# A change to a kernel

A Trainium2 kernel in raw Bass. Each change is traced through the code before it is run; then its result is given, and at the end why.

## The inputs

From the reference program:

~~~python
kernel_name = 'mk_adj_preln_d1_adj_1024_ce7db2'
_drawn_inputs = setup_inputs
def setup_inputs(seed: int = 0):
    np.random.seed(seed)
    _w = jnp.asarray
    def _rec_inputs():
        import jax
        import jax.numpy as jnp
        _gk = jax.random.key(seed)
        x = -0.0003929 + 0.9999 * jax.random.normal(jax.random.fold_in(_gk, 1), (32, 512, 1024), jnp.float32)
        _w = (1.0 + jnp.arange(512, dtype=jnp.float32)) ** -0.5
        _w = _w / _w.mean()
        _pij = jnp.clip(0.0078125 * _w[:, None] * _w[None, :], 0.0, 1.0)
        _a = jax.random.uniform(jax.random.fold_in(_gk, 2), (512, 512)) < _pij
        _a = jnp.logical_or(_a, jnp.swapaxes(_a, -1, -2))
        _a = jnp.logical_or(_a, jnp.eye(512, dtype=bool))
        _af = _a.astype(jnp.float32)
        _af = _af * jax.random.uniform(jax.random.fold_in(_gk, 3), (512, 512), jnp.float32, 0.05, 0.198159)
        adj = _af
        return x, adj
    x, adj = _rec_inputs()
    def _L0_gnn_setup():
        import jax, jax.numpy as jnp
        import numpy as np
        NEG_SLOPE = 0.01
        key = jax.random.key(seed)
        k1, k2, k3, k4, k5 = jax.random.split(key, 5)
        B, C, N, O = (32, 512, 1024, 512)
        x = jax.random.normal(k1, (B, C, N), dtype=jnp.float32)
        wq = jax.random.normal(k2, (C,), dtype=jnp.float32) * (1.0 / np.sqrt(C))
        wk = jax.random.normal(k3, (C,), dtype=jnp.float32) * (1.0 / np.sqrt(C))
        wm = jax.random.normal(k4, (O, C), dtype=jnp.float32) * (1.0 / np.sqrt(C))
        bm = jax.random.normal(k5, (O,), dtype=jnp.float32) * 0.01
        return {'x': x, 'wq': wq, 'wk': wk, 'wm': wm, 'bm': bm}
    _L0_gnn_all = _L0_gnn_setup()
    _L0_gnn_in = {k: v for k, v in _L0_gnn_all.items() if k in ('wq', 'wk', 'bm', )}
    del _L0_gnn_all
    return {
        "x": x,
        "adj": adj,
        "L0_gnn_wq": _L0_gnn_in["wq"],
        "L0_gnn_wk": _L0_gnn_in["wk"],
        "L0_gnn_bm": _L0_gnn_in["bm"],
    }
def setup_inputs(seed=0):
    import zlib
    import numpy as np
    out = dict(_drawn_inputs(seed))
    spreads = {}
    factors = {'L0_gnn_wq': 8.0, 'L0_gnn_wk': 8.0, 'L0_gnn_bm': 6.631}
    for name, (base, spread) in spreads.items():
        noise = np.random.default_rng([zlib.crc32(name.encode()), seed]).standard_normal(out[name].shape)
        drawn = base * np.exp(spread * noise) if base else spread * noise
        out[name] = jnp.asarray(drawn.astype(out[name].dtype))
    for name, factor in factors.items():
        out[name] = (out[name] * factor).astype(out[name].dtype)
    return out
~~~

## The kernel

This version passes the check below. Parts that the changes do not touch are left out, as marked.

~~~python
from contextlib import ExitStack
import concourse.bass as bass
from concourse import mybir
F32 = mybir.dt.float32
F16 = mybir.dt.float16
I32 = mybir.dt.int32
ALU = mybir.AluOpType
ACT = mybir.ActivationFunctionType
AX = mybir.AxisListType
P = 128
H_SCALE = 2.0 ** 10
P_SCALE = 2.0 ** 15
V_BITS = 2.0 ** 9
# ... lines 14 to 16 left out
NEWTON = 3
RATIO_CAP = 80.0
def gnn_layer(nc, x, adj, wq, wk, bm, out):
    B, C, N = x.shape
    O = adj.shape[0]
    CT, NT, OT = C // P, N // P, O // P
    HALF = N // 2
    U = 2 * OT
    G = 2 * NT
    RING = 3
    MIX = 4
    assert C == O == 512 and HALF == 512 and B % 2 == 0 and B >= 8
    PAIRS = B // 2 - 1
    with ExitStack() as ctx:
        def sb(name, shape, dt=F32):
            return ctx.enter_context(nc.sbuf_tensor(name, shape, dt))
        def bank(name):
            return ctx.enter_context(nc.psum_tensor(name, [P, 512], F32))
        def sem(name):
            return ctx.enter_context(nc.semaphore(name))
        xs = sb("xs", [P, CT, N])
# ... lines 38 to 45 stand in the diff
        den_row = sb("den_row", [P, 2, N])
        den_out = sb("den_out", [P, N])
        y = sb("y", [P, 2, HALF])
        res = sb("res", [P, U, HALF])
        wmT_hi = sb("wmT_hi", [P, CT, O], F16)
        wmT_lo = sb("wmT_lo", [P, CT, O], F16)
        wm_nat = sb("wm_nat", [P, OT, C])
        wqk = sb("wqk", [P, CT, 4], F16)
        ident = sb("ident", [P, P])
        bias_o = sb("bias_o", [P, OT])
# ... lines 56 to 61 stand in the diff
        rows = sb("rows", [P, OT + 2])
        pow2 = sb("pow2", [P, OT + 2])
        inv2 = sb("inv2", [P, OT + 2])
        stats = sb("stats", [P, CT, 2, 6])
        moments = sb("moments", [P, CT, 2])
        var_eps = sb("var_eps", [P, CT])
# ... lines 68 to 70 left out
        ln_scale = sb("ln_scale", [P, 2, CT])
        ln_shift = sb("ln_shift", [P, 2, CT])
# ... lines 73 to 79 left out
        den_part = sb("den_part", [P, 2, NT])
        den = sb("den", [P, NT])
        ab_col = sb("ab_col", [P, 2, NT])
        den_dram = nc.dram_tensor("den_rows", (2, P, NT), F32, kind="Internal").ap()
        ab_dram = nc.dram_tensor("ab_rows", (2, NT, P), F32, kind="Internal").ap()
        mix = [bank(f"mix{i}") for i in range(MIX)]
# ... lines 86 to 97 stand in the diff
        s_su = sem("scaling_chain")
        s_wqk = sem("wqk_ready")
        s_wm = sem("wm_scaled")
        s_wt = sem("wmT_transposed")
        s_wh = sem("wmT_hi_ready")
        s_wl = sem("wmT_lo_ready")
        s_ln = sem("ln_chain")
        s_hhi = sem("h_hi_ready")
        s_h32 = sem("h32_ready")
        s_hlo = sem("h_split")
        s_qk = sem("qk_done")
        s_qc = sem("q_chain")
        s_qmT = sem("qmax_spread")
        s_exp = sem("exponentials")
        s_dw = sem("den_rows_written")
        s_dr = sem("den_rows_loaded")
# ... lines 114 to 119 stand in the diff
        s_plo = sem("p_lo_ready")
        s_v = sem("v_psum_done")
        s_vhi = sem("v_hi_ready")
        s_vlo = [sem(f"v_split_{i}") for i in range(2)]
        s_acc = sem("unit_accumulated")
        s_y = [sem(f"relu_done_{i}") for i in range(2)]
        s_add = sem("unit_finished")
        s_st = [sem(f"stored_{k}") for k in range(U)]
# ... lines 128 to 133 stand in the diff
            if not (isinstance(value, int) and value <= 0):
                eng.wait_ge(semaphore, value)
        first, second = (0, 0), (0, 1)
        LN_OPS = 3 + 3 * NEWTON + 2 + 1
        Q_OPS = 9
        DEN_PARTS = 2
        DEN_LEN = N // DEN_PARTS
        D_OPS = NT * DEN_PARTS + 3
# ... lines 142 to 151 stand in the diff
            def load_residual(b, k):
                wait(sp, s_st[k], cnt(b, 16, 0))
                sp.dma_start(res[:, k, :], tile_of(x, b, k)).then_inc(s_xr[k], 16)
            def store(b, k):
                sp.wait_ge(s_add, cnt(b, U, k + 1))
                sp.dma_start(tile_of(out, b, k), res[:, k, :]).then_inc(s_st[k], 16)
            def write_den_rows(b):
                sp.wait_ge(s_exp, cnt(b, 2, 1))
                with nc.allow_non_contiguous_dma(reason="8 floats per partition and row"):
                    sp.dma_start(den_dram.rearrange("r p t -> p r t"), cols[:, b[1], 0:2, :]).then_inc(s_dw, 16)
            def load_den_rows(b):
                sp.wait_ge(s_dw, cnt(b, 16, 16))
                sp.dma_start(den_row[:, :, :].rearrange("p r n -> p (r n)"),
                             den_dram.rearrange("r p t -> (r p t)").partition_broadcast(P)).then_inc(s_dr, 16)
            def write_ab_rows(b):
                sp.wait_ge(s_dn, cnt(b, D_OPS, D_OPS))
# ... lines 168 to 195 stand in the diff
                store(b, 0)
                for k in range(1, U):
                    store(b, k)
                    if one:
                        load_residual(nxt(b), k - 1)
                        if k == 3:
                            write_ab_rows(nxt(b))
                        if k == 4:
                            load_ab_rows(nxt(b))
                    if three and k == 6:
                        for c in range(CT):
                            load_x(nxt(b, 3), c)
                if one:
                    load_residual(nxt(b), U - 1)
                if two:
                    write_den_rows(nxt(b, 2))
                    load_den_rows(nxt(b, 2))
            period((0, 0), True, True, True)
            period((0, 1), True, True, True)
            with sp.Fori(1, PAIRS - 1) as i:
                period((i, 0), True, True, True)
                period((i, 1), True, True, True)
            period((PAIRS - 1, 0), True, True, True)
            period((PAIRS - 1, 1), True, True, False)
            period((PAIRS, 0), True, False, False)
            period((PAIRS, 1), False, False, False)
            for k in range(U):
                sp.wait_ge(s_st[k], 16 * B)
        @block.tensor
# ... lines 225 to 236 stand in the diff
                    for ct in range(CT):
                        for part, hp in enumerate((h_hi, h_lo)):
                            mm = pe.matmul(qk_ps[:, nt, :], hp[:, b[1], ct, nt * P:(nt + 1) * P], wqk[:, ct, :],
                                           start=(ct == 0 and part == 0), stop=(ct == CT - 1 and part == 1))
                mm.then_inc(s_qk, 1)
            def spread_qmax(b):
# ... lines 243 to 250 stand in the diff
                for ct in range(CT):
                    hi, lo = h_hi[:, b[1], ct, nodes], h_lo[:, b[1], ct, nodes]
                    pe.matmul(ps[:, :], hi, wmT_hi[:, ct, :], start=(ct == 0), stop=False)
# ... lines 254 to 286 stand in the diff
            spread_qmax(first)
            pe.wait_ge(s_wl, CT)
# ... lines 289 to 295 stand in the diff
                period((i, 0), True, True)
                period((i, 1), True, True)
            period((PAIRS, 0), True, False)
# ... lines 299 to 306 stand in the diff
                act.wait_ge(s_w, 16)
                for ot in range(OT):
                    act.activation(scrap_wm[:, ot, :], wm_nat[:, ot, :], ACT.Abs,
                                   accum_out=rows[:, ot:ot + 1]).then_inc(s_abs, 1)
            def weights_upper():
# ... lines 312 to 327 stand in the diff
                act.activation(cols[:, b[1], 2, :], logs[:, 2, :], ACT.Exp, scale=1.0 - LEAK).then_inc(s_exp, 1)
            def leak(b, t):
                hf, nt = divmod(t, NT)
                if t == 0:
                    act.wait_ge(s_ar, cnt(b, 16, 16))
                    act.wait_ge(s_exp, cnt(b, 2, 1))
                wait(act, s_plo, cnt(b, G, t - RING + 1 if t >= RING else 0))
                act.activation(ring[t % RING][:, :], ab_row[:, 1, hf * HALF:(hf + 1) * HALF], ACT.Copy,
                               scale=cols[:, b[1], 1, nt:nt + 1]).then_inc(s_lk, 1)
            def p_upper(b, t):
                hf, nt = divmod(t, NT)
                act.wait_ge(s_p, cnt(b, G, t + 1))
                if nt == 0:
                    wait(act, s_acc, cnt(b, U, OT * (hf + 1) - U))
# ... lines 342 to 348 stand in the diff
                act.wait_ge(s_acc, cnt(b, U, k + 1))
# ... lines 350 to 365 stand in the diff
                for nt in range(NT):
                    p_upper(b, NT + nt)
                    if nt < NT - 2:
                        leak(b, NT + nt + 2)
                    if nt == 2:
                        relu(b, 0)
                    if nt == 4:
                        relu(b, 1)
                    if nt == 6:
                        relu(b, 2)
                relu(b, 3)
# ... lines 377 to 409 stand in the diff
                period((i, 0), True, True)
                period((i, 1), True, True)
            period((PAIRS, 0), True, False)
            period((PAIRS, 1), False, False)
        @block.vector
        def _(dve):
            def scaled_weights():
                n = [0]
                def link(ins):
                    n[0] += 1
# ... lines 420 to 425 stand in the diff
                link(dve.reciprocal(inv2[:, :], pow2[:, :]))
                for i in range(2):
                    dve.tensor_scalar(wqk_col[:, i, :], wqk_col[:, i, :], inv2[:, OT + i:OT + i + 1], Q_BITS,
                                      ALU.mult, ALU.mult).then_inc(s_su, 1)
                dve.tensor_scalar(unscale_o[:, :], pow2[:, 0:OT], 1.0 / (V_BITS * P_SCALE), None,
                                  ALU.mult).then_inc(s_su, 1)
                dve.tensor_scalar(unscale_q[:, :], pow2[:, OT:OT + 2], 1.0 / (Q_BITS * H_SCALE), None,
                                  ALU.mult).then_inc(s_su, 1)
                n[0] += 4
                dve.wait_ge(s_su, n[0])
                hi = wqk[:, :, :].rearrange("p t (i s) -> p s i t", s=2)
                link(dve.tensor_copy(hi[:, 0], wqk_col[:, :, :]))
                dve.tensor_tensor(hi[:, 1], wqk_col[:, :, :], hi[:, 0], ALU.subtract).then_inc(s_wqk, 1)
            def weights_lower():
                for ct in range(CT):
                    dve.wait_ge(s_wh, ct + 1)
# ... lines 442 to 450 stand in the diff
                n = [1]
                def link(ins):
                    ins.then_inc(s_ln, 1)
                    n[0] += 1
                    dve.wait_ge(s_ln, cnt(b, LN_OPS, n[0]))
                dve.wait_ge(s_ln, cnt(b, LN_OPS, 1))
                dve.memset(half_y2[:, :], 0.0)
                for ct in range(CT):
                    ins = dve.bn_aggr(moments[:, ct, :], stats[:, ct, :, :].rearrange("p s j -> p (s j)"))
                link(ins)
                link(dve.tensor_scalar(var_eps[:, :], moments[:, :, 1], EPS, None, ALU.add))
                link(dve.tensor_scalar(rstd[:, :].bitcast(I32), var_eps[:, :].bitcast(I32), -0.5, float(0x5F3759DF),
                                       ALU.mult, ALU.add))
                for _ in range(NEWTON):
                    link(dve.scalar_tensor_tensor(out=half_y2[:, :], in0=rstd[:, :], scalar=-0.5, in1=rstd[:, :],
                                                  op0=ALU.mult, op1=ALU.mult))
                    link(dve.tensor_tensor(t_y[:, :], half_y2[:, :], var_eps[:, :], ALU.mult))
                    link(dve.scalar_tensor_tensor(out=rstd[:, :], in0=t_y[:, :], scalar=1.5, in1=rstd[:, :],
                                                  op0=ALU.add, op1=ALU.mult))
                link(dve.tensor_scalar(ln_scale[:, b[1], :], rstd[:, :], H_SCALE, None, ALU.mult))
# ... lines 471 to 476 stand in the diff
                dve.tensor_tensor(h_lo[:, b[1], ct, :], h32[:, ct % 2, :], h_hi[:, b[1], ct, :],
                                  ALU.subtract).then_inc(s_hlo, 1)
            def q_link(b, n, ins):
                ins.then_inc(s_qc, 1)
                dve.wait_ge(s_qc, cnt(b, Q_OPS, n))
            def q_head(b):
                dve.wait_ge(s_qk, cnt(b, 1, 1))
                q_link(b, 1, dve.tensor_copy(qk4[:, :, :], qk_ps))
                parts = qk4[:, :, :].rearrange("p t (i s) -> p s i t", s=2)
                q_link(b, 2, dve.tensor_tensor(qs[:, :, :], parts[:, 0], parts[:, 1], ALU.add))
                for i in range(2):
                    q_link(b, 3 + i, dve.tensor_scalar(qk[:, i, :], qs[:, i, :], unscale_q[:, i:i + 1], None,
                                                       ALU.mult))
                dve.tensor_reduce(qmax_p[:, :], qk[:, 0, :], AX.X, ALU.max).then_inc(s_qc, 1)
            def q_tail(b):
                dve.wait_ge(s_qmT, cnt(b, 1, 1))
                q_link(b, 6, dve.tensor_reduce(qmax[:, :], qmax_ps, AX.X, ALU.max))
                dve.tensor_scalar(logs[:, 0, :], qk[:, 0, :], qmax[:, 0:1], None, ALU.subtract).then_inc(s_qc, 1)
                dve.tensor_scalar(logs[:, 1, :], qk[:, 0, :], qmax[:, 0:1], LEAK, ALU.subtract,
                                  ALU.mult).then_inc(s_qc, 1)
                dve.tensor_scalar(logs[:, 2, :], qk[:, 1, :], qmax[:, 0:1], RATIO_CAP, ALU.add,
                                  ALU.min).then_inc(s_qc, 1)
            def denominator(b, nt):
                if nt == 0:
                    dve.wait_ge(s_exp, cnt(b, 2, 2))
                    dve.wait_ge(s_dr, cnt(b, 16, 16))
                for part in range(DEN_PARTS):
                    done = nt * DEN_PARTS + part
                    nodes = slice(part * DEN_LEN, (part + 1) * DEN_LEN)
                    if done >= DEN_PARTS:
                        dve.wait_ge(s_dn, cnt(b, D_OPS, done + 1 - DEN_PARTS))
                    dve.scalar_tensor_tensor(out=den_out[:, nodes], in0=den_row[:, 0, nodes],
                                             scalar=cols[:, b[1], 2, nt:nt + 1], in1=den_row[:, 1, nodes],
                                             op0=ALU.mult, op1=ALU.max,
                                             accum_out=den_part[:, part, nt:nt + 1]).then_inc(s_dn, 1)
            def row_scales(b):
                dve.wait_ge(s_dn, cnt(b, D_OPS, NT * DEN_PARTS))
                dve.tensor_tensor(den[:, :], den_part[:, 0, :], den_part[:, 1, :], ALU.add).then_inc(s_dn, 1)
                dve.wait_ge(s_dn, cnt(b, D_OPS, D_OPS - 2))
                dve.reciprocal(ab_col[:, 1, :], den[:, :]).then_inc(s_dn, 1)
                dve.wait_ge(s_dn, cnt(b, D_OPS, D_OPS - 1))
                dve.tensor_tensor(ab_col[:, 0, :], cols[:, b[1], 2, :], ab_col[:, 1, :], ALU.mult).then_inc(s_dn, 1)
            def weight(b, t):
                hf, nt = divmod(t, NT)
                if t == 0:
                    dve.wait_ge(s_ar, cnt(b, 16, 16))
                    dve.wait_ge(s_exp, cnt(b, 2, 1))
                dve.wait_ge(s_lk, cnt(b, G, t + 1))
                dve.scalar_tensor_tensor(out=ring[t % RING][:, :], in0=ab_row[:, 0, hf * HALF:(hf + 1) * HALF],
                                         scalar=cols[:, b[1], 0, nt:nt + 1], in1=ring[t % RING][:, :],
                                         op0=ALU.mult, op1=ALU.max).then_inc(s_p, 1)
            def p_lower(b, t):
                hf, nt = divmod(t, NT)
                dve.wait_ge(s_phi, cnt(b, G, t + 1))
                dve.scalar_tensor_tensor(out=p_lo[:, hf, nt, :], in0=ring[t % RING][:, :], scalar=P_SCALE,
# ... lines 532 to 608 stand in the diff
            pool.wait_ge(s_id, 1)
            pool.affine_select(out=ident[:, :], in_=ident[:, :], compare_op=ALU.is_equal, fill=0.0, base=0,
# ... lines 611 to 619 stand in the diff
                pool.tensor_tensor(res[:, k, :], res[:, k, :], y[:, k % 2, :], ALU.add).then_inc(s_add, 1)
            def period(b):
                for k in range(U):
                    finish(b, k)
            period((0, 0))
            period((0, 1))
            with pool.Fori(1, PAIRS) as i:
                period((i, 0))
                period((i, 1))
            period((PAIRS, 0))
            period((PAIRS, 1))
_INS = ["x", "adj", "L0_gnn_wq", "L0_gnn_wk", "L0_gnn_bm"]
# ... lines 632 to 647 left out
~~~

## The check

Each version is built for the chip and then run in the instruction-level simulator with its race detector on. The run must end, and the outputs must be finite and agree with the reference within bounds. A version can fail by a data race, a semaphore race, a deadlock, NaN or inf, wrong values, a read of memory that it has not written, or a refusal by the build. The simulator fills memory that was never written with NaN and refuses most reads of bytes that still belong to an earlier tile.

## Change 1, to the kernel above

~~~diff
--- before.py
+++ after.py
@@ -38,8 +38,8 @@
         h_hi = sb("h_hi", [P, 2, CT, N], F16)
         h_lo = sb("h_lo", [P, 2, CT, N], F16)
         h32 = sb("h32", [P, 2, N])
-        v_hi = sb("v_hi", [P, NT, O], F16)
-        v_lo = sb("v_lo", [P, NT, O], F16)
+        v_hi = sb("v_hi", [P, 2, NT, O], F16)
+        v_lo = sb("v_lo", [P, 2, NT, O], F16)
         p_hi = sb("p_hi", [P, 2, NT, HALF], F16)
         p_lo = sb("p_lo", [P, 2, NT, HALF], F16)
         ab_row = sb("ab_row", [P, 2, N])
@@ -56,6 +56,7 @@
         unscale_o = sb("unscale_o", [P, OT])
         unscale_q = sb("unscale_q", [P, 2])
         wqk_row = den_out[:, :].rearrange("p (i c) -> p i c", i=2)
+        x_second = res[:, :, :].rearrange("p (c h) n -> p c (h n)", h=2)
         scrap_wm = den_row[:, :, :].rearrange("p r (h c) -> p (r h) c", h=2)
         scrap_wqk = y
         wqk_col = sb("wqk_col", [P, 2, CT])
@@ -86,12 +87,15 @@
         ring = [bank(f"p_ring{i}") for i in range(RING)]
         small = bank("small")
         wmT_ps = mix
-        assert CT == 4
+        first_rows = ring + [small]
+        assert CT == 4 and NT == 8
         qk_ps = small[:, 0:4 * NT].rearrange("p (t j) -> p t j", j=4)
         qmax_ps = small[:, 128:256]
-        s_wv = sem("wq_wk_bm_loaded")
+        s_wr = sem("wq_wk_rows_loaded")
+        s_wv = sem("wq_wk_bm_columns_loaded")
         s_w = sem("wm_loaded")
         s_x = [sem(f"x_loaded_{c}") for c in range(CT)]
+        s_x1 = [sem(f"x1_loaded_{c}") for c in range(CT)]
         s_xr = [sem(f"x_residual_loaded_{k}") for k in range(U)]
         s_id = sem("identity_ready")
         s_abs = sem("abs_sums")
@@ -114,6 +118,7 @@
         s_dn = sem("denominator_chain")
         s_aw = sem("ab_rows_written")
         s_ar = sem("ab_rows_loaded")
+        s_a1 = sem("first_ab_rows_spread")
         s_lk = sem("leak_ready")
         s_p = sem("weight_ready")
         s_phi = sem("p_hi_ready")
@@ -128,6 +133,8 @@
         def nxt(b, by=1):
             j = b[1] + by
             return (b[0] + j // 2, j % 2)
+        def at(b, batch):
+            return isinstance(b[0], int) and b == batch
         def cnt(b, per, n):
             return b[0] * (2 * per) + (b[1] * per + n)
         def wait(eng, semaphore, value):
@@ -142,10 +149,11 @@
         block = ctx.enter_context(nc.Block())
         @block.sync
         def _(sp):
+            def channels(b, c):
+                return x[b[0] * 2 + b[1], c * P:(c + 1) * P, :]
             def load_x(b, c):
                 wait(sp, s_h32, cnt(b, CT, c + 1 - CT))
-                src = x[b[0] * 2 + b[1], c * P:(c + 1) * P, :]
-                sp.dma_start(xs[:, c, :], src).then_inc(s_x[c], 16)
+                sp.dma_start(xs[:, c, :], channels(b, c)).then_inc(s_x[c], 16)
             def tile_of(tensor, b, k):
                 hf, ot = divmod(k, OT)
                 return tensor[b[0] * 2 + b[1], ot * P:(ot + 1) * P, hf * HALF:(hf + 1) * HALF]
@@ -168,28 +176,21 @@
                 with nc.allow_non_contiguous_dma(reason="2048 floats into node order"):
                     sp.dma_start(ab_dram.rearrange("r t p -> p r t"), ab_col[:, :, :]).then_inc(s_aw, 16)
             def load_ab_rows(b):
-                sp.wait_ge(s_aw, cnt(b, 16, 16))
+                sp.wait_ge(s_aw, cnt(b, 16, 0))
                 sp.dma_start(ab_row[:, :, :].rearrange("p r n -> p (r n)"),
                              ab_dram.rearrange("r t p -> (r t p)").partition_broadcast(P)).then_inc(s_ar, 16)
             for c in range(CT):
-                load_x(first, c)
-            for i, w in enumerate((wq, wk)):
-                sp.dma_start(wqk_row[:, i, :], w.partition_broadcast(P)).then_inc(s_wv, 16)
-                with nc.allow_non_contiguous_dma(reason="512 weights, once"):
-                    sp.dma_start(wqk_col[:, i, :], w.rearrange("(t p) -> p t", p=P)).then_inc(s_wv, 16)
-            with nc.allow_non_contiguous_dma(reason="512 biases, once"):
-                sp.dma_start(bias_o[:, :], bm.rearrange("(t p) -> p t", p=P)).then_inc(s_wv, 16)
-            sp.dma_start(wm_nat[:, :, :], adj.rearrange("(t p) c -> p t c", p=P)).then_inc(s_w, 16)
+                sp.dma_start(xs[:, c, :], channels(first, c)).then_inc(s_x[c], 16)
+            sp.wait_ge(s_w, 16)
             for c in range(CT):
-                load_x(second, c)
+                sp.dma_start(x_second[:, c, :], channels(second, c)).then_inc(s_x1[c], 16)
             write_den_rows(first)
             load_den_rows(first)
+            for c in range(CT):
+                sp.dma_start(xs[:, c, :], channels((1, 0), c)).then_inc(s_x[c], 16)
             for k in range(U):
+                sp.wait_ge(s_h32, CT + k // 2 + 1)
                 load_residual(first, k)
-            write_ab_rows(first)
-            load_ab_rows(first)
-            for c in range(CT):
-                load_x((1, 0), c)
             write_den_rows(second)
             load_den_rows(second)
             def period(b, one, two, three):
@@ -225,12 +226,13 @@
         def _(pe):
             def transposed_weights():
                 pe.wait_ge(s_id, 2)
-                pe.wait_ge(s_wm, 1)
-                for ct in range(CT):
-                    for ot in range(OT):
+                for ot in range(OT):
+                    pe.wait_ge(s_wm, ot + 1)
+                    for ct in range(CT):
                         mm = pe.transpose(wmT_ps[ct][:, ot * P:(ot + 1) * P],
                                           wm_nat[:, ot, ct * P:(ct + 1) * P], ident[:, :])
-                    mm.then_inc(s_wt, 1)
+                        if ot == OT - 1:
+                            mm.then_inc(s_wt, 1)
             def project_qk(b):
                 pe.wait_ge(s_hlo, cnt(b, CT, CT))
                 for nt in range(NT):
@@ -243,8 +245,10 @@
                 pe.wait_ge(s_qc, cnt(b, Q_OPS, 5))
                 pe.transpose(qmax_ps, qmax_p[:, 0:1].to_broadcast([P, P]), ident[:, :]).then_inc(s_qmT, 1)
             def v_tile(b, nt):
-                if nt < MIX:
-                    wait(pe, s_y[nt % 2], cnt(b, U // 2, (nt + MIX) // 2 + 1 - U // 2))
+                if nt < MIX and at(b, second):
+                    pe.wait_ge(s_vlo[nt % 2], (nt + MIX) // 2 + 1)
+                elif nt < MIX:
+                    wait(pe, s_y[nt % 2], cnt(b, U // 2, (nt + MIX) // 2 + 1 - U))
                 else:
                     pe.wait_ge(s_vlo[nt % 2], cnt(b, NT // 2, (nt - MIX) // 2 + 1))
                 ps, nodes = mix[nt % MIX], slice(nt * P, (nt + 1) * P)
@@ -254,33 +258,44 @@
                     pe.matmul(ps[:, :], hi, wmT_lo[:, ct, :], start=False, stop=False)
                     mm = pe.matmul(ps[:, :], lo, wmT_hi[:, ct, :], start=False, stop=(ct == CT - 1))
                 mm.then_inc(s_v, 1)
-            def unit(b, k):
+            def unit(b, k, one):
                 hf, ot = divmod(k, OT)
-                if k < MIX:
-                    pe.wait_ge(s_vlo[k % 2], cnt(b, NT // 2, (k + MIX) // 2 + 1))
+                if k >= MIX:
+                    pe.wait_ge(s_y[k % 2], cnt(b, U // 2, (k - MIX) // 2 + 1))
+                elif one:
+                    pe.wait_ge(s_vlo[k % 2], cnt(nxt(b), NT // 2, (k + MIX) // 2 + 1))
                 else:
-                    pe.wait_ge(s_y[k % 2], cnt(b, U // 2, (k - MIX) // 2 + 1))
+                    pe.wait_ge(s_y[k % 2], cnt(b, U // 2, (k + MIX) // 2 + 1 - U // 2))
                 ps, chans = mix[k % MIX], slice(ot * P, (ot + 1) * P)
                 for nt in range(NT):
-                    if k == 0:
-                        pe.wait_ge(s_vlo[nt % 2], cnt(b, NT // 2, nt // 2 + 1))
+                    if k == 0 and nt < 2:
+                        pe.wait_ge(s_vlo[nt], cnt(b, NT // 2, NT // 2))
                     if ot == 0:
                         pe.wait_ge(s_plo, cnt(b, G, NT * hf + nt + 1))
-                    pe.matmul(ps[:, :], v_hi[:, nt, chans], p_hi[:, hf, nt, :], start=(nt == 0), stop=False)
-                    pe.matmul(ps[:, :], v_hi[:, nt, chans], p_lo[:, hf, nt, :], start=False, stop=False)
-                    mm = pe.matmul(ps[:, :], v_lo[:, nt, chans], p_hi[:, hf, nt, :],
+                    pe.matmul(ps[:, :], v_hi[:, b[1], nt, chans], p_hi[:, hf, nt, :], start=(nt == 0), stop=False)
+                    pe.matmul(ps[:, :], v_hi[:, b[1], nt, chans], p_lo[:, hf, nt, :], start=False, stop=False)
+                    mm = pe.matmul(ps[:, :], v_lo[:, b[1], nt, chans], p_hi[:, hf, nt, :],
                                    start=False, stop=(nt == NT - 1))
                 mm.then_inc(s_acc, 1)
+            def spread_first_ab():
+                pe.wait_ge(s_dn, D_OPS)
+                for r in range(2):
+                    for t in range(NT):
+                        mm = pe.transpose(first_rows[2 * r + t // 4][:, (t % 4) * P:(t % 4 + 1) * P],
+                                          ab_col[:, r, t:t + 1].to_broadcast([P, P]), ident[:, :])
+                mm.then_inc(s_a1, 1)
+            def v_phase(b):
+                for nt in range(NT):
+                    if nt == 1:
+                        project_qk(b)
+                    if nt == 4:
+                        spread_qmax(b)
+                    v_tile(b, nt)
             def period(b, one, two):
                 for k in range(U):
-                    unit(b, k)
-                if one:
-                    for nt in range(NT):
-                        if two and nt == 2:
-                            project_qk(nxt(b, 2))
-                        if two and nt == 5:
-                            spread_qmax(nxt(b, 2))
-                        v_tile(nxt(b), nt)
+                    unit(b, k, one)
+                if two:
+                    v_phase(nxt(b, 2))
             transposed_weights()
             pe.wait_ge(s_wqk, 1)
             project_qk(first)
@@ -289,7 +304,12 @@
             for nt in range(NT):
                 v_tile(first, nt)
             project_qk(second)
-            spread_qmax(second)
+            for nt in range(NT):
+                if nt == 1:
+                    spread_qmax(second)
+                if nt == 5:
+                    spread_first_ab()
+                v_tile(second, nt)
             period((0, 0), True, True)
             period((0, 1), True, True)
             with pe.Fori(1, PAIRS) as i:
@@ -299,8 +319,16 @@
             period((PAIRS, 1), False, False)
         @block.scalar
         def _(act):
+            def load_weights():
+                for i, w in enumerate((wq, wk)):
+                    act.dma_start(wqk_row[:, i, :], w.partition_broadcast(P)).then_inc(s_wr, 16)
+                act.dma_start(wm_nat[:, :, :], adj.rearrange("(t p) c -> p t c", p=P)).then_inc(s_w, 16)
+                with nc.allow_non_contiguous_dma(reason="512 weights and biases, once"):
+                    for i, w in enumerate((wq, wk)):
+                        act.dma_start(wqk_col[:, i, :], w.rearrange("(t p) -> p t", p=P)).then_inc(s_wv, 16)
+                    act.dma_start(bias_o[:, :], bm.rearrange("(t p) -> p t", p=P)).then_inc(s_wv, 16)
             def absolute_sums():
-                act.wait_ge(s_wv, 16 * 5)
+                act.wait_ge(s_wr, 16 * 2)
                 for i in range(2):
                     act.activation(scrap_wqk[:, i, :], wqk_row[:, i, :], ACT.Abs,
                                    accum_out=rows[:, OT + i:OT + i + 1]).then_inc(s_abs, 1)
@@ -312,16 +340,23 @@
                 for ct in range(CT):
                     act.wait_ge(s_wt, ct + 1)
                     act.activation(wmT_hi[:, ct, :], wmT_ps[ct][:, :], ACT.Copy).then_inc(s_wh, 1)
-            def normalise(b, ct):
+            def h_upper(b, ct):
                 if ct == 0:
                     act.wait_ge(s_ln, cnt(b, LN_OPS, LN_OPS))
                     wait(act, s_v, cnt(b, NT, -NT))
-                shift, scale = ln_shift[:, b[1], ct:ct + 1], ln_scale[:, b[1], ct:ct + 1]
-                act.activation(h_hi[:, b[1], ct, :], xs[:, ct, :], ACT.Relu, bias=shift,
-                               scale=scale).then_inc(s_hhi, 1)
+                src = x_second if at(b, second) else xs
+                act.activation(h_hi[:, b[1], ct, :], src[:, ct, :], ACT.Relu, bias=ln_shift[:, b[1], ct:ct + 1],
+                               scale=ln_scale[:, b[1], ct:ct + 1]).then_inc(s_hhi, 1)
+            def normalise(b, ct):
+                h_upper(b, ct)
                 wait(act, s_hlo, cnt(b, CT, ct - 1))
-                act.activation(h32[:, ct % 2, :], xs[:, ct, :], ACT.Relu, bias=shift,
-                               scale=scale).then_inc(s_h32, 1)
+                src = x_second if at(b, second) else xs
+                act.activation(h32[:, ct % 2, :], src[:, ct, :], ACT.Relu, bias=ln_shift[:, b[1], ct:ct + 1],
+                               scale=ln_scale[:, b[1], ct:ct + 1]).then_inc(s_h32, 1)
+            def copy_first_a(hf):
+                act.wait_ge(s_a1, 1)
+                act.activation(ab_row[:, 0, hf * HALF:(hf + 1) * HALF], first_rows[hf][:, :],
+                               ACT.Copy).then_inc(s_ar, 4)
             def exponentials(b):
                 act.wait_ge(s_qc, cnt(b, Q_OPS, Q_OPS))
                 act.activation(cols[:, b[1], 0:2, :], logs[:, 0:2, :], ACT.Exp).then_inc(s_exp, 1)
@@ -342,7 +377,7 @@
                 act.activation(p_hi[:, hf, nt, :], ring[t % RING][:, :], ACT.Copy, scale=P_SCALE).then_inc(s_phi, 1)
             def v_upper(b, nt):
                 act.wait_ge(s_v, cnt(b, NT, nt + 1))
-                act.activation(v_hi[:, nt, :], mix[nt % MIX][:, :], ACT.Copy,
+                act.activation(v_hi[:, b[1], nt, :], mix[nt % MIX][:, :], ACT.Copy,
                                scale=1.0 / H_SCALE).then_inc(s_vhi, 1)
             def relu(b, k):
                 hf, ot = divmod(k, OT)
@@ -350,16 +385,17 @@
                 wait(act, s_add, cnt(b, U, k - 1))
                 act.activation(y[:, k % 2, :], mix[k % MIX][:, :], ACT.Relu, bias=bias_o[:, ot:ot + 1],
                                scale=unscale_o[:, ot:ot + 1]).then_inc(s_y[k % 2], 1)
-            def v_slots(b, two):
+            def half_0(b, v, first_tile=0):
                 leak(b, 0)
                 leak(b, 1)
                 for nt in range(NT):
-                    v_upper(b, nt)
+                    if v and nt + first_tile < NT:
+                        v_upper(v, nt + first_tile)
                     p_upper(b, nt)
                     if nt < NT - 2:
                         leak(b, nt + 2)
-                    if two and nt == 5:
-                        exponentials(nxt(b))
+                    if v and not first_tile and nt == 5:
+                        exponentials(v)
             def period(b, one, two):
                 leak(b, NT)
                 leak(b, NT + 1)
@@ -377,33 +413,34 @@
                 relu(b, 4)
                 if two:
                     normalise(nxt(b, 2), 0)
+                    normalise(nxt(b, 2), 1)
                 relu(b, 5)
                 if two:
-                    normalise(nxt(b, 2), 1)
                     normalise(nxt(b, 2), 2)
+                    normalise(nxt(b, 2), 3)
                 relu(b, 6)
+                if one and not two:
+                    half_0(nxt(b), None)
+                relu(b, 7)
                 if two:
-                    normalise(nxt(b, 2), 3)
-                relu(b, 7)
-                if one:
-                    v_slots(nxt(b), two)
+                    half_0(nxt(b), nxt(b, 2))
+            load_weights()
             absolute_sums()
             for ct in range(CT):
-                normalise(first, ct)
+                h_upper(first, ct)
             weights_upper()
             exponentials(first)
-            for nt in range(NT):
+            for nt in range(CT):
                 v_upper(first, nt)
             for ct in range(CT):
                 normalise(second, ct)
-            leak(first, 0)
-            leak(first, 1)
-            for nt in range(NT):
-                p_upper(first, nt)
-                if nt < NT - 2:
-                    leak(first, nt + 2)
-                if nt == 3:
-                    exponentials(second)
+                v_upper(first, CT + ct)
+            exponentials(second)
+            for nt in range(5):
+                v_upper(second, nt)
+            copy_first_a(0)
+            copy_first_a(1)
+            half_0(first, second, 5)
             period((0, 0), True, True)
             period((0, 1), True, True)
             with act.Fori(1, PAIRS) as i:
@@ -420,6 +457,7 @@
                     ins.then_inc(s_su, 1)
                     dve.wait_ge(s_su, n[0])
                 dve.wait_ge(s_abs, OT + 2)
+                dve.wait_ge(s_wv, 16 * 3)
                 link(dve.tensor_scalar(rows[:, :], rows[:, :], 1e-25, 1e30, ALU.max, ALU.min))
                 link(dve.tensor_scalar(pow2[:, :].bitcast(I32), rows[:, :].bitcast(I32), 0x7F800000, None,
                                        ALU.bitwise_and))
@@ -442,9 +480,14 @@
                     dve.tensor_tensor(wmT_lo[:, ct, :], wmT_ps[ct][:, :], wmT_hi[:, ct, :],
                                       ALU.subtract).then_inc(s_wl, 1)
             def statistics(b, ct):
-                dve.wait_ge(s_x[ct], cnt(b, 16, 16))
+                if at(b, second):
+                    src = x_second
+                    dve.wait_ge(s_x1[ct], 16)
+                else:
+                    src = xs
+                    dve.wait_ge(s_x[ct], 16 if at(b, first) else cnt(b, 16, 0))
                 for s in range(2):
-                    ins = dve.bn_stats(stats[:, ct, s, :], xs[:, ct, s * HALF:(s + 1) * HALF])
+                    ins = dve.bn_stats(stats[:, ct, s, :], src[:, ct, s * HALF:(s + 1) * HALF])
                 if ct == CT - 1:
                     ins.then_inc(s_ln, 1)
             def normaliser(b):
@@ -471,6 +514,19 @@
                 dve.scalar_tensor_tensor(out=ln_shift[:, b[1], :], in0=moments[:, :, 0], scalar=-H_SCALE,
                                          in1=rstd[:, :], op0=ALU.mult, op1=ALU.mult).then_inc(s_ln, 1)
                 assert n[0] + 1 == LN_OPS
+            def h_full_first(ct):
+                dve.wait_ge(s_ln, LN_OPS)
+                wait(dve, s_hlo, ct - 1)
+                dve.tensor_scalar(h32[:, ct % 2, :], xs[:, ct, :], ln_scale[:, 0, ct:ct + 1],
+                                  ln_shift[:, 0, ct:ct + 1], ALU.mult, ALU.add).then_inc(s_h32, 1)
+            def h_lower_first(ct):
+                dve.wait_ge(s_hhi, ct + 1)
+                dve.wait_ge(s_h32, ct + 1)
+                dve.scalar_tensor_tensor(out=h_lo[:, 0, ct, :], in0=h32[:, ct % 2, :], scalar=0.0,
+                                         in1=h_hi[:, 0, ct, :], op0=ALU.max, op1=ALU.subtract).then_inc(s_hlo, 1)
+            def copy_first_b(hf):
+                dve.wait_ge(s_a1, 1)
+                dve.tensor_copy(ab_row[:, 1, hf * HALF:(hf + 1) * HALF], first_rows[2 + hf][:, :]).then_inc(s_ar, 4)
             def h_lower(b, ct):
                 dve.wait_ge(s_hhi, cnt(b, CT, ct + 1))
                 dve.wait_ge(s_h32, cnt(b, CT, ct + 1))
@@ -532,77 +588,94 @@
                                          in1=p_hi[:, hf, nt, :], op0=ALU.mult, op1=ALU.subtract).then_inc(s_plo, 1)
             def v_lower(b, nt):
                 dve.wait_ge(s_vhi, cnt(b, NT, nt + 1))
-                dve.scalar_tensor_tensor(out=v_lo[:, nt, :], in0=mix[nt % MIX][:, :], scalar=1.0 / H_SCALE,
-                                         in1=v_hi[:, nt, :], op0=ALU.mult,
+                dve.scalar_tensor_tensor(out=v_lo[:, b[1], nt, :], in0=mix[nt % MIX][:, :], scalar=1.0 / H_SCALE,
+                                         in1=v_hi[:, b[1], nt, :], op0=ALU.mult,
                                          op1=ALU.subtract).then_inc(s_vlo[nt % 2], 1)
-            def v_slots(b, two):
+            def half_0(b, v, stats_of, first_tile=0):
                 weight(b, 0)
                 for nt in range(NT):
                     if nt < NT - 1:
                         weight(b, nt + 1)
-                    v_lower(b, nt)
+                    if v and nt + first_tile < NT:
+                        v_lower(v, nt + first_tile)
                     p_lower(b, nt)
-                    if two and nt == 2:
-                        q_head(nxt(b))
-                    if two and nt == 4:
-                        q_tail(nxt(b))
-            def period(b, one, two):
+                    if v and not first_tile and nt == 1:
+                        q_head(v)
+                    if v and not first_tile and nt == 3:
+                        q_tail(v)
+                    if stats_of and nt >= NT - CT:
+                        statistics(stats_of, nt - NT + CT)
+            def period(b, one, two, three):
+                if one and not two:
+                    for nt in range(NT):
+                        denominator(nxt(b), nt)
+                    row_scales(nxt(b))
                 weight(b, NT)
                 for nt in range(NT):
                     if nt < NT - 1:
                         weight(b, NT + nt + 1)
-                    if one:
+                    if two:
                         denominator(nxt(b), nt)
                     p_lower(b, NT + nt)
-                if one:
+                if two:
                     row_scales(nxt(b))
-                if two:
-                    for ct in range(CT):
-                        statistics(nxt(b, 2), ct)
+                    if at(b, first):
+                        for ct in range(CT):
+                            statistics(nxt(b, 2), ct)
                     normaliser(nxt(b, 2))
                     for ct in range(CT):
                         h_lower(nxt(b, 2), ct)
                 if one:
-                    v_slots(nxt(b), two)
+                    half_0(nxt(b), nxt(b, 2) if two else None, nxt(b, 3) if three else None)
             for ct in range(CT):
                 statistics(first, ct)
             normaliser(first)
+            h_full_first(0)
+            h_full_first(1)
             scaled_weights()
-            for ct in range(CT):
-                h_lower(first, ct)
+            h_lower_first(0)
+            h_lower_first(1)
+            h_full_first(2)
+            h_full_first(3)
+            h_lower_first(2)
+            h_lower_first(3)
             weights_lower()
             q_head(first)
             q_tail(first)
-            v_lower(first, 0)
             statistics(second, 0)
             statistics(second, 1)
-            v_lower(first, 1)
+            v_lower(first, 0)
             statistics(second, 2)
             statistics(second, 3)
-            for nt in range(NT):
-                denominator(first, nt)
-                if nt < NT - 2:
-                    v_lower(first, nt + 2)
-            row_scales(first)
             normaliser(second)
+            v_lower(first, 1)
+            denominator(first, 0)
+            v_lower(first, 2)
+            denominator(first, 1)
             for ct in range(CT):
                 h_lower(second, ct)
-            weight(first, 0)
-            for nt in range(NT):
-                if nt < NT - 1:
-                    weight(first, nt + 1)
-                p_lower(first, nt)
-                if nt == 1:
-                    q_head(second)
-                if nt == 2:
-                    q_tail(second)
-            period((0, 0), True, True)
-            period((0, 1), True, True)
-            with dve.Fori(1, PAIRS) as i:
-                period((i, 0), True, True)
-                period((i, 1), True, True)
-            period((PAIRS, 0), True, False)
-            period((PAIRS, 1), False, False)
+                v_lower(first, 3 + ct)
+                denominator(first, 2 + ct)
+            v_lower(first, 7)
+            denominator(first, 6)
+            q_head(second)
+            denominator(first, 7)
+            row_scales(first)
+            q_tail(second)
+            for nt in range(5):
+                v_lower(second, nt)
+            copy_first_b(0)
+            copy_first_b(1)
+            half_0(first, second, None, 5)
+            period((0, 0), True, True, True)
+            period((0, 1), True, True, True)
+            with dve.Fori(1, PAIRS - 1) as i:
+                period((i, 0), True, True, True)
+                period((i, 1), True, True, True)
+            period((PAIRS - 1, 0), True, True, True)
+            period((PAIRS - 1, 1), True, True, False)
+            period((PAIRS, 0), True, False, False)
+            period((PAIRS, 1), False, False, False)
         @block.gpsimd
         def _(pool):
             pool.memset(ident[:, :], 1.0).then_inc(s_id, 1)
@@ -611,9 +684,8 @@
                                pattern=[[-1, P]], channel_multiplier=1).then_inc(s_id, 1)
             pool.wait_ge(s_su, 3)
             for ot in range(OT):
-                ins = pool.tensor_scalar(wm_nat[:, ot, :], wm_nat[:, ot, :], inv2[:, ot:ot + 1], V_BITS,
-                                         ALU.mult, ALU.mult)
-            ins.then_inc(s_wm, 1)
+                pool.tensor_scalar(wm_nat[:, ot, :], wm_nat[:, ot, :], inv2[:, ot:ot + 1], V_BITS,
+                                   ALU.mult, ALU.mult).then_inc(s_wm, 1)
             def finish(b, k):
                 pool.wait_ge(s_xr[k], cnt(b, 16, 16))
                 pool.wait_ge(s_y[k % 2], cnt(b, U // 2, k // 2 + 1))
~~~

### Trace

1. The hunks in order.
- `v_hi`, `v_lo` gain a slot dimension of 2.
- `x_second` is a view of `res`.
- `first_rows = ring + [small]`. New semaphores `s_wr`, `s_x1`, `s_a1`, and `at()`.
- SP: weight loads go; the second x goes to `x_second`; the first `ab` DRAM trip goes; `load_ab_rows` waits `cnt(b, 16, 0)`; residual loads wait on `s_h32`.
- PE: weight transposes run ot-outer; `v_tile` and `unit` waits change; `spread_first_ab` and `v_phase` are new; v runs two batches ahead.
- ACT: `load_weights`, `h_upper`, `copy_first_a`, `half_0`, new order.
- DVE: `h_full_first`, `h_lower_first`, `copy_first_b`, statistics three batches ahead, new order.
- Pool: `s_wm` rises once per ot.

2. Space. The large SBUF tensors per partition are: xs 16 KiB, h_hi and h_lo 32, h32 8, v 32, p 32, ab_row 8, den_row 8, den_out 4, y 4, res 16, wmT 8, wm_nat 8, about 176 KiB with the small ones, against about 208 usable. PSUM stays at 4 + 3 + 1 = 8 banks.

3. Weights. `s_wr` gets 2×16 and ACT waits 32. `s_wv` gets 3×16 and DVE waits 48 before using `wqk_col`. ACT's later use of `bias_o` follows DVE through `s_wqk`, PE and the q chain. `s_wm` runs 1 to 4, and `transposed_weights` waits `ot + 1`. Each `mix[ct]` signals `s_wt` only at ot 3, so all four column blocks are in. Closed.

4. Does aliasing `res` lose x? `x_second[:, c]` covers k = 2c and 2c+1. `load_residual(first, k)` follows `s_h32 >= CT + k // 2 + 1`; for k = 0 that is 5, the second batch's ct 0; for k = 7 it is 8. The h32 activation follows `h_upper` on ACT, a strict FIFO, and both follow `s_ln`, hence the statistics. The view is written under `s_x1` before `bn_stats` reads it. Closed.

5. Loads of (1,0) into xs carry no direct wait. `write_den_rows(first)` ahead of them waits `s_exp >= 1`, which needs the q chain, which needs `s_hlo >= 4`, and each `h_lower_first` waits on both `s_hhi` and `s_h32`. All xs readers are therefore done. The `s_x` values are 16, then 32 for (1,0): `cnt((1,0),16,0)` = 32. For (1,1) it is 48, and its load waits `s_h32 >= 8 + c + 1`, the h32 of (1,0). These agree.

6. The first h. DVE writes mult-add into h32 without Relu; `h_lower_first` applies max 0.0 before subtracting. `h_full_first(2)` waits `s_hlo >= 1`, (3) waits 2, both issued earlier on DVE. ACT's first h32 write (second, ct 0) waits `s_hlo >= 3`, which frees slot 0. `s_h32` passes from DVE to ACT only after all four DVE increments, through `exponentials(first)`. Values match up to rounding.

7. `mix` banks. `v_tile(second, 0)` waits `s_vlo[0] >= 3`, which is `v_lower(first, 4)`; nt 3 waits `s_vlo[1] >= 4`, tile 7. For (1,0), nt 0 waits `s_y[0] >= 8 + 3 - 8 = 3`, relu(first, 4). `unit(first, 0)` waits `s_vlo[0] >= 4 + 3 = 7`, tile 4 of second. At (PAIRS,1), `one` is false and the wait names relu k+4 of the batch before. Each names the bank's last reader.

8. v slots. `v_phase(nxt(b, 2))` follows every unit of b on PE, and the Trainium skill states that MATMULs complete in program order. `v_upper` waits `s_v`, so overwriting slot b[1] follows all its reads. `unit` waits for 4 on both parities of its own batch. Closed.

9. Can `spread_first_ab` overwrite `qmax_ps` before it is read? It writes all of `small` and waits only `s_dn >= D_OPS`, while DVE runs `row_scales(first)` before `q_tail(second)`. However, it is issued at nt 5, after `v_tile(second, 4)`, whose wait is `s_vlo[0] >= cnt(second, 4, 1)` = 5. That fifth increment is `v_lower(second, 0)`, placed after `q_tail(second)`, and the qmax reduce is waited for by `q_link`. That wait orders the overwrite.

10. `ab` rows. A transpose of a broadcast column t gives ab[p, t] at column p on every partition; index 2r + t//4 puts A in ring 0 and 1, B in ring 2 and small. ACT reads two banks, DVE the other two. Four increments of 4 make 16, and `leak(first, 0)` waits 16 before writing ring 0, so ring 2 is read as well. `s_ar` then goes to 32 by DMA. `s_aw` is 16 for (0,1): `cnt` = 16. `ab_col` is next rewritten after DVE has passed `s_a1`.
The Trainium skill says compute semaphores rise by 1, and to dedicate a semaphore to a DMA, zero at first use; here both are bent. No partial sum can meet the 16, and the second load is issued only after those 16 were waited for, so no count is ambiguous; builder acceptance of 4 is a residual risk.

11. Prologue cycle? ACT: v_upper(first) 0..3, then normalise(second, ct) and v_upper(first, 4+ct). Normalise 2 needs `s_hlo` 5, `h_lower(second, 0)`, reached by DVE after v_lower 0..2 and two denominators, whose rows SP loads before its residual waits. v_upper 6 needs v_tile 6, which needs v_lower 2. DVE's v_lower 6 needs v_upper 6, which ACT issues before normalise 3; h_lower 3 needs that ACT step, whose `s_hlo` 6 is h_lower 1. `q_head(second)` needs project_qk after v_tile 7, which needs v_lower 3. `spread_qmax` at nt 1 needs q_head only; `q_tail` then proceeds. `copy_first_*` need v_tile(second, 4), whose need is v_lower(second, 0), done ahead. No cycle.

12. Steady state. In `half_0`, q_head at nt 1 follows v_lower 1, and project_qk precedes v_tile 1. q_tail at nt 3 needs the spread at PE nt 4, which needs only v_tile 3 and q_head. exponentials at nt 5 follow. `statistics(nxt(b,3))` needs SP past store 6, hence relu 6, issued before `half_0`; the loads there need all of normalise(nxt 2), also before relu 6. The first period calls statistics for (1,0), and then `half_0` for (1,1), so each batch is counted once; `three` is false only at (PAIRS-1,1) and after, as in SP.

13. Tail. In (PAIRS,0) DVE runs denominators first; their `s_dr` comes from SP's end of (PAIRS-1,1). ACT's early half 0 waits units 0..3 of b by `s_acc`, and `ab_row` is reloaded after store 4, hence after all 16 `p_lower`. den_row is reloaded after exponentials that follow the earlier denominators. Closed.

14. No race, cycle or wrong index was found. The riskiest new access is the overwrite of `small`, closed by the `s_vlo` wait of `v_tile(second, 4)`; what remains is the mixed increments on `s_ar`. The forecast is a pass.

Verdict before the run: it passes the check (chance of passing: 84 in 100).

### Result

The version failed with a data race.

~~~text
RaceCondition: Single-core race (core 0)
READ(h_hi) without proper synchronization with prior op WRITE(h_hi) which is Activation instruction #88, but this READ is only synchronized with Activation instructions through #87.
Prior Instruction I-3307 : ACT Activation wait:S[v_psum_done]>=8 out=[dt.float16@h_hi_set:[[8192, 128], [1, 1024]]] in=[dt.float32@xs_set:[[4096, 128], [1, 1024]], dt.float32@ln_shift_set:[[8, 128], [1, 1]], dt.float32@ln_scale_set:[[8, 128], [1, 1]], 0] func=ActivationFunctionType.Relu  update:S[h_hi_ready]++1
Current Instruction I-1253 :  PE Matmult wait:S[relu_done_0]>=3 out=[dt.float32@mix0_set:[[512, 128], [1, 512]]] in=[dt.float16@wmT_hi_set:[[2048, 128], [1, 512]], dt.float16@h_hi_set:[[8192, 128], [1, 128]]] start_tensor_calc=True stop_tensor_calc=False tile_size=(128, 128) tile_position=(0, 0) 
~~~

## Trying a fix

The message sets PE Matmult I-1253, which reads `h_hi` after `relu_done_0` >= 3, against ACT Activation I-3307, which writes it after `v_psum_done` >= 8. Those waits identify `v_tile((1, 0), 0)` and `h_upper((1, 0), 0)`: 8 + 3 - 8 = 3 and 16 - 8 = 8. Count 3 is relu 4 of batch (0, 0), which ACT issues before `normalise(nxt(b, 2), 0)`. The new `v_phase` calls `project_qk(b)`, whose `s_hlo` wait covers all of h, only at `nt == 1`, so tile 0 runs ahead of it. The prologue has `project_qk` before tile 0 for both batches. A repair must make tile 0 wait for all four channel tiles of both `h_hi` and `h_lo`. One `s_hlo` wait at the head of `v_phase` does so for every later batch and keeps the change's order.

~~~diff
--- before.py
+++ after.py
@@ -286,4 +286,5 @@
                 mm.then_inc(s_a1, 1)
             def v_phase(b):
+                pe.wait_ge(s_hlo, cnt(b, CT, CT))
                 for nt in range(NT):
                     if nt == 1:
~~~

`h_lower` waits on `s_hhi` before raising `s_hlo`, so the added wait covers both operands. No deadlock should follow: these `h_lower` calls need `normalise`, which ACT issues before relu 6 and which needs only units already issued on PE, and they need no tile of this `v_phase`. SBUF, PSUM and increment counts stay as they are. The main remaining risk is a later fault that the early race hid, in the loop or the tail. Chance of passing: 88 in 100.

The patched version passed the check.

The run confirms that the added wait ends the race and that no second fault stops the check; the patched version was not run on a chip. It cures the fault. Tile 0 now waits for all four channel tiles, giving up any overlap with part of h; `project_qk` repeats that wait.

"needs only units already issued on PE" is false: `normalise` also waits on `s_ln`, `s_v` and `s_hlo`, and the `s_v` count comes from earlier tiles.

## Why change 1 failed

The deciding rule, that engines are ordered only by semaphores, is in the Trainium skill's architecture page, which calls unsynchronised access a real hazard. Before the change, PE had passed the `s_hlo` wait of `project_qk` for a batch a period ahead of its tiles, or in the prologue. A chip could read the h of two batches earlier; whether its timing would was not run.

The trace in hindsight. Step 12 is where the fault was passed over: "q_head at nt 1 follows v_lower 1, and project_qk precedes v_tile 1." That leaves v_tile 0 ahead of `project_qk`, yet no step asked what makes its operands ready. Step 7 computed `s_y[0] >= 3` as relu(first, 4) correctly but only as bank reuse, and step 8 looked only at v slots.

Reading `period` on ACT would have shown `relu(b, 4)` printed before `normalise(nxt(b, 2), 0)`.

Step 14's "No race, cycle or wrong index was found" therefore does not hold as a conclusion, and its "riskiest new access", the overwrite of `small`, was not the access that raced. Its residual risk, the mixed increments on `s_ar`, did not fail: the patched version keeps them.

To carry over. When a change reorders work on one engine, check each reader that relied on a wait inside an earlier call: for every operand it reads, find a wait that still stands before it on that engine, in its own call or an earlier one, and not only a wait for the PSUM bank it overwrites.
